# A change to a kernel

A Trainium2 kernel in raw Bass for eight cores. Each change is traced through the code before it is run; then its result is given, and at the end why.

## The inputs

From the reference program:

~~~python
kernel_name = 'mk_prb_d1_jaxref_1024_a08d0b'
def setup_inputs(seed: int = 0):
    np.random.seed(seed)
    _w = jnp.asarray
    def _L0_attn_setup():
        import jax, jax.numpy as jnp
        import numpy as np
        NUM_HEADS = 16
        PAD_ID = 0.0
        key = jax.random.key(seed)
        ks = jax.random.split(key, 9)
        B, T, C = (2, 2048, 1024)
        x = jax.random.normal(ks[0], (B, T, C), dtype=jnp.float32)
        lim = (6.0 / (C + C)) ** 0.5
        def w(k):
            return jax.random.uniform(k, (C, C), dtype=jnp.float32, minval=-lim, maxval=lim)
        def b(k):
            return jax.random.uniform(k, (C,), dtype=jnp.float32)
        return {'x': x, 'wq_w': w(ks[1]), 'wq_b': b(ks[2]), 'wk_w': w(ks[3]), 'wk_b': b(ks[4]), 'wv_w': w(ks[5]), 'wv_b': b(ks[6]), 'wo_w': w(ks[7]), 'wo_b': b(ks[8])}
    _L0_attn_in = _L0_attn_setup()
    def _L0_ffn_setup():
        import jax, jax.numpy as jnp
        import numpy as np
        B, S, D_MODEL, D_HIDDEN = (4, 2048, 1024, 4096)
        def act_quant(x):
            scale = 127.0 / jnp.clip(jnp.max(jnp.abs(x), axis=-1, keepdims=True), 1e-05)
            return jnp.clip(jnp.round(x * scale), -128, 127) / scale
        def weight_quant(w):
            scale = 1.0 / jnp.clip(jnp.mean(jnp.abs(w)), 1e-05)
            return jnp.clip(jnp.round(w * scale), -1, 1) / scale
        def bit_linear(x, w):
            xq = x + jax.lax.stop_gradient(act_quant(x) - x)
            wq = w + jax.lax.stop_gradient(weight_quant(w) - w)
            return jnp.einsum('bsd,hd->bsh', xq, wq)
        def depthwise_conv1d(x_bcl, w, b):
            y = jax.lax.conv_general_dilated(x_bcl, w, window_strides=(1,), padding=[(1, 1)], dimension_numbers=('NCH', 'OIH', 'NCH'), feature_group_count=x_bcl.shape[1])
            return y + b[None, :, None]
        key = jax.random.key(seed)
        ks = jax.random.split(key, 5)
        lim1 = 1.0 / np.sqrt(D_MODEL)
        lim2 = 1.0 / np.sqrt(D_HIDDEN)
        limc = 1.0 / np.sqrt(3.0)
        return {'x': jax.random.normal(ks[0], (B, S, D_MODEL), dtype=jnp.float32), 'w1': jax.random.uniform(ks[1], (D_HIDDEN, D_MODEL), jnp.float32, -lim1, lim1), 'conv_w': jax.random.uniform(ks[2], (D_HIDDEN, 1, 3), jnp.float32, -limc, limc), 'conv_b': jax.random.uniform(ks[3], (D_HIDDEN,), jnp.float32, -limc, limc), 'w2': jax.random.uniform(ks[4], (D_MODEL, D_HIDDEN), jnp.float32, -lim2, lim2)}
    _L0_ffn_in = _L0_ffn_setup()
    _d = {
        "L0_attn_x": _L0_attn_in["x"],
        "L0_attn_wq_w": _L0_attn_in["wq_w"],
        "L0_attn_wq_b": _L0_attn_in["wq_b"],
        "L0_attn_wk_w": _L0_attn_in["wk_w"],
        "L0_attn_wk_b": _L0_attn_in["wk_b"],
        "L0_attn_wv_w": _L0_attn_in["wv_w"],
        "L0_attn_wv_b": _L0_attn_in["wv_b"],
        "L0_attn_wo_w": _L0_attn_in["wo_w"],
        "L0_attn_wo_b": _L0_attn_in["wo_b"],
        "L0_ffn_w1": _L0_ffn_in["w1"],
        "L0_ffn_conv_w": _L0_ffn_in["conv_w"],
        "L0_ffn_conv_b": _L0_ffn_in["conv_b"],
        "L0_ffn_w2": _L0_ffn_in["w2"],
    }
    _x0 = _d["L0_attn_x"]
    _d["L0_attn_x"] = jax.random.normal(jax.random.fold_in(jax.random.key(seed), 1), (8, 2048, 1024), dtype=_x0.dtype)
    del _x0
    return _d
~~~

## The kernel

This version passes the check below. Parts that the changes do not touch are left out, as marked.

~~~python
import numpy as np
import ml_dtypes
from contextlib import ExitStack
import concourse.bass as bass
import concourse.mybir as mybir
from concourse.bass_utils import run_bass_kernel_spmd
from concourse.alu_op_type import AluOpType as OP
F32 = mybir.dt.float32
BF16 = mybir.dt.bfloat16
FP8 = mybir.dt.float8e4
AF = mybir.ActivationFunctionType
AX = mybir.AxisListType.X
T, C, H, DH, DF = 2048, 1024, 16, 64, 4096
NT = T // 128
NCH = C // 128
NJC = DF // 128
NHP = H // 2
QB = 512
NQB = T // QB
TBS = 512
NTB = T // TBS
M32 = 12582912.0
M64 = 6755399441055744.0
EPS = 1e-5
B0 = 20.0
W1CH = 32
W2CH = 32
NP = 5
NB1 = 4
def _build():
    nc = bass.Bass("TRN2", target_bir_lowering=False)
    def din(name, shape, dt=F32):
        return nc.dram_tensor(name, list(shape), dt, kind="ExternalInput").ap()
    x_d = din("x", (T, C))
    wq_d = din("wq_t", (8, 128, 1024)); wk_d = din("wk_t", (8, 128, 1024))
    wv_d = din("wv_t", (4, 128, 2048)); wo_d = din("wo_t", (C, C))
    w1_d = din("w1_t", (C, DF)); w2_d = din("w2_t", (DF, C))
    cw_d = din("cw", (128, 96)); cb_d = din("cb", (128, 32))
    bq_d = din("bq", (128, 8)); bk_d = din("bk", (128, 8))
    bv_d = din("bv", (128, 8)); bob_d = din("bob", (128, C))
# ... lines 41 to 43 left out
    out_d = nc.dram_tensor("out", [T, C], F32, kind="ExternalOutput").ap()
    w1q_d = nc.dram_tensor("w1q_stage", [NJC // 2, 128, 2048], FP8, kind="Internal").ap()
    w2q_d = nc.dram_tensor("w2q_stage", [NJC // 2, 128, 2048], FP8, kind="Internal").ap()
    res_d = nc.dram_tensor("res_stage", [T, C], F32, kind="Internal").ap()
    st = ExitStack()
    E = st.enter_context
    semn, cnt = {}, {}
    def sem(name):
        if name not in semn:
            semn[name] = E(nc.semaphore(name))
            cnt[name] = 0
        return semn[name]
    def inc(name, by=1):
        sem(name); cnt[name] += by
        return cnt[name]
    def val(name):
        sem(name); return cnt[name]
    identf = E(nc.sbuf_tensor("identf_s", [128, 128], F32))
    identb = E(nc.sbuf_tensor("identb_s", [128, 128], BF16))
    ones128 = E(nc.sbuf_tensor("ones128_s", [128, 128], F32))
    bqc = E(nc.sbuf_tensor("bqc", [128, 8], F32))
    bkc = E(nc.sbuf_tensor("bkc", [128, 8], F32))
    bvc = E(nc.sbuf_tensor("bvc", [128, 8], F32))
    cws = E(nc.sbuf_tensor("cws", [128, 96], F32))
    cwe = E(nc.sbuf_tensor("cwe_s", [128, 192], F32))
    cbc = E(nc.sbuf_tensor("cbc", [128, 32], F32))
    meff = E(nc.sbuf_tensor("meff", [128, 1], F32))
    meffneg = E(nc.sbuf_tensor("meffneg", [128, 1], F32))
    keep = E(nc.sbuf_tensor("keep", [128, 16], F32))
    negm = E(nc.sbuf_tensor("negm", [128, 16], F32))
    rstd = E(nc.sbuf_tensor("rstd", [128, 16], F32))
    mvar = E(nc.sbuf_tensor("mvar", [128, 2 * 16], F32))
    mvv = mvar.ap().rearrange("p (t k) -> p t k", k=2)
    vpe = E(nc.sbuf_tensor("vpe", [128, 16], F32))
    mhalf = E(nc.sbuf_tensor("mhalf", [128, 1], F32))
    shc = E(nc.sbuf_tensor("shc", [128, 16], F32))
    bst = E(nc.sbuf_tensor("bst", [128, 2 * 12], F32))
    wsum = E(nc.sbuf_tensor("wsum", [128, 2 * 32], F32))
    sw = E(nc.sbuf_tensor("sw", [128, 2], F32))
    mw = E(nc.sbuf_tensor("mw", [128, 2], F32))
    tiny = E(nc.sbuf_tensor("tiny", [128, 16], F32))
    mx4 = E(nc.sbuf_tensor("mx4", [128, 4], F32))
    rc4 = E(nc.sbuf_tensor("rc4", [128, 4], F32))
    rden = E(nc.sbuf_tensor("rden", [128, 8], F32))
    xqT = E(nc.sbuf_tensor("xqT", [128, NCH * 2048], BF16))
    xqTv = xqT.ap().rearrange("p (c t) -> p c t", c=NCH)
    att = ExitStack()
    A = att.enter_context
    xnT = A(nc.sbuf_tensor("xnT", [128, NCH * 2048], BF16))
    xnTv = xnT.ap().rearrange("p (c t) -> p c t", c=NCH)
    wv_sb = A(nc.sbuf_tensor("wv_sb", [128, 2 * 4096], BF16))
    wqk = A(nc.sbuf_tensor("wqk", [128, 4 * 1024], BF16))
    g_xh = nc.sbuf_tensor("xhead", [128, 8 * 1024], F32); xh = g_xh.__enter__()
    g_xh.__exit__(None, None, None)
    ctx = A(nc.sbuf_tensor("ctx", [128, NCH * 2048], BF16))
    ctxv = ctx.ap().rearrange("p (c t) -> p c t", c=NCH)
    strm = A(nc.sbuf_tensor("strm", [128, 4 * 1024], F32))
    g_z8 = nc.sbuf_tensor("z8", [128, 4 * 1024], FP8); z8 = g_z8.__enter__()
    g_z8.__exit__(None, None, None)
    qbuf = A(nc.sbuf_tensor("qbuf", [128, 2 * 1024], BF16))
    kT = A(nc.sbuf_tensor("kroll", [128, 2 * 2048], BF16))
    kTv = kT.ap().rearrange("p (s t) -> p s t", s=2)
    qT = A(nc.sbuf_tensor("qT", [128, 4 * 512], BF16))
    v_sb = A(nc.sbuf_tensor("v_sb", [128, NT * H * 65], BF16))
    v_v = v_sb.ap().rearrange("p (t h d) -> p t h d", t=NT, h=H)
    probs = A(nc.sbuf_tensor("probs", [128, NP * 1024], BF16))
    cn = A(nc.sbuf_tensor("cn", [128, 2 * 512], BF16))
    cnv = cn.ap().rearrange("p (s q d) -> p s q d", s=2, q=4)
    psV = A(nc.psum_tensor("psV", [128, 1024], F32))
    psQ = A(nc.psum_tensor("psQ", [128, 1024], F32))
    psS = A(nc.psum_tensor("psS", [128, 2048], F32))
    blk = E(nc.Block())
    def on(engname, fn):
        getattr(blk, engname)(fn)
    def w_src(ch):
        if ch < W1CH:
            r, h = ch // 4, ch % 4
            return w1_d[r * 128:(r + 1) * 128, h * 1024:(h + 1) * 1024]
        return w2_d[(ch - W1CH) * 128:(ch - W1CH + 1) * 128, :]
    NW = W1CH + W2CH
    NIT = NHP * NQB
    NSTEP = NIT * NT
    HS = NT - 6
    jobs = []
    head_after = {4: [("k", 0, 0)], 8: [("k", 0, 1)], 12: [("k", 0, 2)], 16: [("k", 0, 3)],
                  5: [("q", 0, 0)], 14: [("q", 1, 0)]}
    V_AT = (5, 6, 6, 7, 7, 8, 9, 9, 10, 10, 11, 12, 13, 14, 15, 16)
    for ti in range(NT):
        head_after.setdefault(V_AT[ti], []).append(("v", ti, 0))
    head_after = {i: head_after.get(i, []) for i in range(NT + 1)}
    for i in range(1, NT + 1):
        jobs += head_after[i]
    strm_items = []
    for n in range(NT):
        strm_items += [("w", ch) for ch in range(4 * n, 4 * n + 4)] + [("x", n)]
    strm_items.insert(strm_items.index(("x", NT - 1)), ("m", 0))
    strm_items += [("gap", 0)] + [("z", ch) for ch in range(NW)]
    part_us = {"w": [1.2], "x": [0.9, 1.2, 0.5, 1.8], "m": [0.3], "gap": [14.0],
               "z": [0.8, 0.8, 0.9]}
    evac_us = {"k": 0.75, "q": 0.75, "v": 0.5, "m": 1.0}
    norm_us = 1.3
    n_pieces = {"k": 8, "q": 8, "v": 8, "m": 1}
    last_piece = {k: n - 1 for k, n in n_pieces.items()}
    piece_cost = {"k": 1.0, "q": 1.0, "v": 0.55, "m": 0.5}
    evac_steps = {"k": 2, "q": 2, "v": 2, "m": 2}
    cap_full = [1.2, 2.4, 2.4, 0.6, 0.6] + [1.8] * 11
    cap_less = [1.0, 2.0, 2.0, 0.4, 0.4] + [1.2] * 11
    due = {}
    for it in range(NIT):
        hp, s0 = it // NQB, it * NT
        big = [("v", (2 * it + m) % NT, 1 + (2 * it + m) // NT) for m in range(2)
               if 2 * it + m < 3 * NT]
        if hp < NHP - 1:
            big.insert(0, ("k", hp + 1, it % NQB))
        if it < NIT - 2:
            big.insert(1 if it >= 4 else 0, ("q", it + 2, 0))
        for m, job in enumerate(big):
            due[job] = max(HS + 1, s0 + (0, 4, 8, 10)[m])
    def place_jobs():
        pieces = {i: [] for i in range(NSTEP)}
        wait_list = sorted(due, key=lambda jb: due[jb])
        free_at, last = [HS + 2, HS + 2], 1
        cur, nxt, credit = None, 0, 0
        for step in range(HS, NSTEP):
            cap = cap_full if step < 25 * NT else cap_less
            credit = min(credit + cap[step % NT], 2.3)
            while credit > 0.3:
                ready = [jb for jb in wait_list if due[jb] <= step]
                small = [jb for jb in ready if jb[0] == "m"]
                big = [jb for jb in ready if jb[0] in "kqv"]
                free = [b for b in (1 - last, last) if free_at[b] <= step]
                if cur is not None and small and n_pieces[cur[0]] - nxt >= 3 and (
                        free_at[1 - bank[cur]] <= step):
                    job, p, b = small[0], 0, 1 - bank[cur]
                elif cur is not None:
                    job, p, b = cur, nxt, bank[cur]
                elif free and ready:
                    job, p, b = (big or small)[0], 0, free[0]
                else:
                    break
                if p == 0:
                    wait_list.remove(job)
                    bank[job] = last = b
                pieces[step].append((job, p))
                credit -= piece_cost[job[0]]
                if p == n_pieces[job[0]] - 1:
                    free_at[b] = step + evac_steps[job[0]]
                    cur = None if job == cur else cur
                else:
                    cur, nxt = job, p + 1
        assert cur is None and not wait_list, (cur, wait_list)
        return pieces
    bank = {j: n % 2 for n, j in enumerate(jobs)}
    step_pieces = place_jobs()
    room = []
    for i in range(NSTEP):
        used = sum(evac_us[j[0]] for j, p in step_pieces[i] if p == last_piece[j[0]])
        used += norm_us if i % NT == 1 and i >= NT else 0
        room.append(1.1 - used)
    room_at, acc = [], 0.0
    for i in range(NSTEP):
        acc = max(0.0, acc + room[i]) if HS + 2 <= i < NSTEP - 40 else acc
        room_at.append(max(acc, room_at[-1] if i else 0.0))
    total_us = sum(sum(part_us[k]) for k, _ in strm_items)
    step_strm = {i: [] for i in range(NSTEP)}
    ready_m = 0
    acc = 0.0
    for kind, n in strm_items:
        for part, us in enumerate(part_us[kind]):
            pos = acc / total_us * room_at[-1]
            i = next(i for i in range(NSTEP) if room_at[i] > pos)
            if kind != "gap":
                step_strm[i].append((kind, n, part))
            if kind == "m":
                ready_m = i
            acc += us
    due[("m", 0, 0)] = ready_m + 4
    step_pieces = place_jobs()
    first_z = min(i for i in range(NSTEP) for e in step_strm[i] if e[0] == "z")
    done_at = {jb: step for step in range(NSTEP) for jb, p in step_pieces[step]}
    assert done_at[("m", 0, 0)] < first_z
    assert all(done_at[("q", it, 0)] < it * NT - 2 for it in range(2, NIT))
    assert all(done_at[("k", hp, b)] < hp * 64 + 4 * b - 2 for hp in range(1, NHP) for b in range(4))
    assert all(done_at[("v", ti, q)] < q * 128 + ti - 1 for q in range(1, 4) for ti in range(NT))
    step_jobs = {i: [j for j, p in step_pieces[i] if p == last_piece[j[0]]] for i in range(NSTEP)}
    for i in range(NSTEP):
        jobs += step_jobs[i]
    bank[("t", NIT - 1, 0)] = 1 - bank[jobs[-1]]
    jobs.append(("t", NIT - 1, 0))
    jidx = {j: n for n, j in enumerate(jobs)}
    prev_in_bank = {j: max((n for n, e in enumerate(jobs[:jidx[j]]) if bank[e] == bank[j]),
                           default=None) for j in jobs}
    NJOB = len(jobs)
    J_QKV = max(n for n, j in enumerate(jobs) if j[0] in "kqv") + 1
    T_DMA = 16 * (NT // 2)
    pv_at = {i: [] for i in range(HS, NSTEP + 1)}
    for g in range(HS - 1, NSTEP):
        late = {0: 2, 1: 1, 2: 1}.get(g % NT, 0)
        pv_at[g + 1 + late].append(g)
    def slot(j):
        n = bank[j]
        return psQ[:, n * 512:(n + 1) * 512]
    loads = [e for e in strm_items if e[0] in "wxz"]
    lidx = {e: n for n, e in enumerate(loads)}
    def strm_slot(e):
        b = lidx[e] % 4
        return strm[:, b * 1024:(b + 1) * 1024]
    def a_sync(q):
        for i in range(NT):
            b = i % 8
            if i >= 8:
# ... lines 255 to 270 left out
        def strm_load(n):
            kind, m = loads[n]
            b = n % 4
            if n >= 4:
                q.wait_ge(sem("sm_done"), n - 3)
            src = x_d[m * 128:(m + 1) * 128, :] if kind == "x" else w_src(m)
            q.dma_start(out=strm[:, b * 1024:(b + 1) * 1024],
                        in_=src).then_inc(sem(f"sm_l{b}"), 16)
            if n >= 4 and loads[n - 4][0] == "z":
                z_store(loads[n - 4][1])
        def xq_turn(n):
            q.wait_ge(sem("xq_w"), n + 1)
            q.dma_start_transpose(out=xqTv[:, :, n * 128:(n + 1) * 128],
                                  in_=qbuf[:, (n % 2) * 1024:(n % 2 + 1) * 1024]
                                  ).then_inc(sem(f"xq_t{n % 2}"), 16)
        def ctx_turn(it):
            hp, qb = it // NQB, it % NQB
            q.wait_ge(sem("cn_w"), 2 * (it + 1))
            q.dma_start_transpose(
                out=ctxv[:, hp, qb * 512:(qb + 1) * 512].rearrange("p (j t) -> p j t", j=4),
                in_=cn[:, (it % 2) * 512:(it % 2 + 1) * 512]
            ).then_inc(sem(f"ctx_t{it % 2}"), 16)
        for n in range(4):
            strm_load(n)
        for i in range(HS, NSTEP):
            it, st_ = divmod(i, NT)
            if st_ == 1 and 1 <= it:
                ctx_turn(it - 1)
            for kind, n, part in step_strm[i]:
                if part == len(part_us[kind]) - 1 and kind in "wxz":
                    if lidx[(kind, n)] + 4 < len(loads):
                        strm_load(lidx[(kind, n)] + 4)
# ... lines 303 to 307 left out
    WQST = 16 * (NW // 4)
    def a_gload(g):
# ... lines 310 to 342 left out
        for it in range(NIT - 1):
# ... lines 344 to 347 left out
            if qb == 1 and hp + 2 < NHP:
                o = (hp % 2) * 2048
                g.wait_ge(sem("pq_pe"), jidx[("k", hp, 3)] + 1)
                g.wait_ge(sem("pq_pe"), jidx[("q", 4 * hp + 3, 0)] + 1)
                g.dma_start(out=wqk[:, o + 1024:o + 2048], in_=wk_d[hp + 2]).then_inc(
                    sem(f"wk_l{hp % 2}"), 16)
# ... lines 354 to 357 left out
    def a_scalar_consts(s):
        s.dma_start(out=identb[:], in_=idb_d[:]).then_inc(sem("cstb"), 16)
        for dst, src in [(bqc[:], bq_d[:]), (bkc[:], bk_d[:])]:
            s.dma_start(out=dst, in_=src).then_inc(sem("cstq"), 16)
    on("scalar", a_scalar_consts)
    CST = 16 * 6
    def a_scalar(s):
        def tile_evac(i):
            for half in range(2):
                n = 2 * i + half
                s.wait_ge(sem("ln_t"), n + 1)
                s.activation(out=xnTv[:, 4 * half:4 * half + 4, i * 128:(i + 1) * 128],
                             in_=psS[:, 1024 + half * 512:1536 + half * 512].rearrange(
                                 "p (c t) -> p c t", c=4),
                             func=AF.Identity).then_inc(sem("ln_e"), 1)
        def exps(i):
            s.wait_ge(sem("p_s"), i + 1)
            if i >= NP:
                s.wait_ge(sem("p_pv"), i - NP + 1)
            b = 0 if i < HS else i % 2
            s.activation(out=probs[:, (i % NP) * 1024:(i % NP + 1) * 1024],
                         in_=psS[:, b * 1024:(b + 1) * 1024],
                         func=AF.Exp, scale=0.125, bias=-B0).then_inc(sem("p_e"), 1)
# ... lines 381 to 389 left out
    def a_tensor(t):
        t.wait_ge(sem("cstb"), 16)
        def tile_transpose(i):
            t.wait_ge(sem("ln_x"), i + 1)
            b = i % 2
            for half in range(2):
                if i >= 1:
                    t.wait_ge(sem("ln_e"), 2 * i + half - 1)
                for j in range(4):
                    c = 4 * half + j
                    o = 1024 + half * 512 + j * 128
                    mm = t.matmul(psS[:, o:o + 128],
                                  qbuf[:, b * 1024 + c * 128:b * 1024 + (c + 1) * 128],
                                  identb[:], start=True, stop=True)
                mm.then_inc(sem("ln_t"), 1)
        def piece(job, p):
            kind, a, b = job
            if p == 0 and prev_in_bank[job] is not None:
                t.wait_ge(sem("pq_ev"), prev_in_bank[job] + 1)
            ps = slot(job)
            if kind == "k":
                if p == 0:
                    t.wait_ge(sem(f"wk_l{a % 2}"), 16 * (a // 2 + 1))
                    if a == 0:
                        t.wait_ge(sem("ln_e"), 8 * (b + 1))
                o = (a % 2) * 2048 + 1024 + p * 128
                mm = t.matmul(ps, wqk[:, o:o + 128], xnTv[:, p, b * 512:(b + 1) * 512],
                              start=(p == 0), stop=(p == 7))
            elif kind == "q":
                hp, qb = a // NQB, a % NQB
                if p == 0:
                    t.wait_ge(sem(f"wq_l{hp % 2}"), 16 * (hp // 2 + 1))
                    if hp == 0:
                        t.wait_ge(sem("ln_e"), 8 * (qb + 1))
                o = (hp % 2) * 2048 + p * 128
                mm = t.matmul(ps, wqk[:, o:o + 128], xnTv[:, p, qb * 512:(qb + 1) * 512],
                              start=(p == 0), stop=(p == 7))
            elif kind == "v":
                if p == 0:
                    t.wait_ge(sem(f"wv_l{b}"), 16)
                    if b == 0:
                        t.wait_ge(sem("ln_e"), 2 * (a + 1))
                mm = t.matmul(ps[:, 0:256], xnTv[:, p, a * 128:(a + 1) * 128],
                              wv_sb[:, b * 2048 + p * 256:b * 2048 + (p + 1) * 256],
                              start=(p == 0), stop=(p == 7))
            else:
                t.wait_ge(sem("ws_r"), 1)
                mm = t.matmul(ps[:, 0:2], ones128[:], tiny[:, 2:4], start=True, stop=True)
            if p == last_piece[kind]:
                mm.then_inc(sem("pq_pe"), 1)
        def scores(g):
            it, kc = divmod(g, NT)
            hp = it // NQB
            if 1 <= g < HS:
                t.wait_ge(sem("p_e"), g)
            elif g == HS:
                t.wait_ge(sem("ln_e"), 2 * NT)
                t.wait_ge(sem("p_e"), HS)
            elif g > HS:
                t.wait_ge(sem("p_e"), g - 1)
            b = 0 if g < HS else g % 2
            if kc == 0:
                t.wait_ge(sem("pq_ev"), jidx[("q", it, 0)] + 1)
            if it % NQB == 0 and kc % 4 == 0:
                t.wait_ge(sem("pq_ev"), jidx[("k", hp, kc // 4)] + 1)
            for hh in range(2):
                rows = slice(64 * hh, 64 * hh + 64)
                mm = t.matmul(psS[:, b * 1024 + hh * 512:b * 1024 + (hh + 1) * 512],
                              kTv[rows, hp % 2, kc * 128:(kc + 1) * 128],
                              qT[rows, (it % 4) * 512:(it % 4 + 1) * 512],
                              start=True, stop=True)
            mm.then_inc(sem("p_s"), 1)
        def pv(g):
            it, kc = divmod(g, NT)
            hp = it // NQB
            t.wait_ge(sem("p_e"), g + 1)
            if it % NQB == 0:
                t.wait_ge(sem("pq_ev"), jidx[("v", kc, hp // 2)] + 1)
            for hh in range(2):
                if kc == 0 and it >= 1:
                    t.wait_ge(sem("cn_w"), 2 * (it - 1) + hh + 1)
                for qt in range(4):
                    o = (g % NP) * 1024 + hh * 512 + qt * 128
                    mm = t.matmul(psV[:, hh * 512 + qt * 65:hh * 512 + (qt + 1) * 65],
                                  probs[:, o:o + 128], v_v[:, kc, 2 * hp + hh, :],
                                  start=(kc == 0 and qt == 0), stop=(kc == NT - 1),
                                  skip_group_check=True)
            mm.then_inc(sem("p_pv"), 1)
        for i in range(NT + 1):
            if i < NT:
                tile_transpose(i)
            if i >= 8:
                pv(i - 8)
            for job in head_after[i]:
                for p in range(8):
                    piece(job, p)
            if i >= 6:
                scores(i - 6)
        for i in range(HS, NSTEP):
            if i + 1 < NSTEP:
                scores(i + 1)
            for job, p in step_pieces[i]:
                piece(job, p)
            for g in pv_at[i]:
                pv(g)
        for g in pv_at[NSTEP]:
            pv(g)
    on("tensor", a_tensor)
    def a_vector(v):
        v.memset(tiny[:, 4:5], 1.0).then_inc(sem("p0v"), 1)
        v.wait_ge(sem("p0v"), 1)
        v.tensor_scalar(tiny[:, 0:1], tiny[:, 4:5], 2.0 ** -30, 1.0,
                        OP.add, OP.subtract).then_inc(sem("p0v"), 1)
        v.wait_ge(sem("p0v"), 2)
        v.tensor_scalar(tiny[:, 1:2], tiny[:, 0:1], 2.0 ** 30, None,
                        OP.mult).then_inc(sem("p0v"), 1)
        v.wait_ge(sem("p0v"), 3)
        v.tensor_scalar(meff[:], tiny[:, 1:2], M64, M32,
                        OP.mult, OP.add).then_inc(sem("p0v"), 1)
# ... lines 509 to 512 left out
        def dep(instr):
            instr.then_inc(sem("dv"), 1)
            dv[0] += 1
        def stats(i):
            b = i % 8
            c = lambda j, k: bst[:, (i % 2) * 12 + j:(i % 2) * 12 + k]
            xt = xh[:, b * 1024:(b + 1) * 1024]
            v.wait_ge(sem(f"x_l{b}"), 16 * (i // 8 + 1))
            v.bn_stats(c(0, 6), xt[:, 0:512])
            dep(v.bn_stats(c(6, 12), xt[:, 512:1024]))
            v.wait_ge(sem("dv"), dv[0])
            dep(v.bn_aggr(mvar[:, 2 * i:2 * i + 2], c(0, 12)))
            v.wait_ge(sem("dv"), dv[0])
            v.tensor_scalar(keep[:, i:i + 1], xt[:, 0:1], mvar[:, 2 * i:2 * i + 1], 0.0,
                            OP.subtract, OP.not_equal).then_inc(sem("ln_v"), 1)
        def evac(job):
            kind, a, b = job
            ps = slot(job)
            v.wait_ge(sem("pq_pe"), jidx[job] + 1)
            if kind == "k":
                if a >= 2:
                    v.wait_ge(sem("p_s"), 64 * (a - 1))
                v.tensor_scalar(kTv[:, a % 2, b * 512:(b + 1) * 512], ps, bkc[:, a:a + 1], None,
                                OP.add).then_inc(sem("pq_ev"), 1)
            elif kind == "q":
                hp, o = a // NQB, (a % 4) * 512
                if a >= 4:
                    v.wait_ge(sem("p_s"), NT * (a - 3))
                v.tensor_scalar(qT[:, o:o + 512], ps, bqc[:, hp:hp + 1], None,
                                OP.add).then_inc(sem("pq_ev"), 1)
            elif kind == "v":
                ev = v.tensor_scalar(v_v[:, a, 4 * b:4 * b + 4, 0:64],
                                ps[:, 0:256].rearrange("p (h d) -> p h d", h=4),
                                keep[:, a:a + 1], None, OP.mult)
                if b == 0:
                    v.tensor_copy(v_v[:, a, :, 64:65],
                                  keep[:, a:a + 1].unsqueeze(1).to_broadcast([128, H, 1])
                                  ).then_inc(sem("pq_ev"), 1)
                else:
                    ev.then_inc(sem("pq_ev"), 1)
            elif kind == "t":
                hp, qb = a // NQB, a % NQB
                v.tensor_scalar(ctxv[:, hp, qb * 512:(qb + 1) * 512], ps, bvc[:, hp:hp + 1], None,
                                OP.add).then_inc(sem("pq_ev"), 1)
            else:
                v.tensor_scalar(mw[:], ps[:, 0:2], 1.0 / (C * DF), 1e-5,
                                OP.mult, OP.max).then_inc(sem("pq_ev"), 1)
                v.wait_ge(sem("pq_ev"), jidx[job] + 1)
                v.reciprocal(sw[:], mw[:])
                v.tensor_scalar(cws[:], cws[:], mw[:, 0:1], None, OP.mult)
                v.tensor_scalar(cwe[:], cwe[:], mw[:, 0:1], None,
                                OP.mult).then_inc(sem("wmv"), 1)
        def norm(it):
            s2 = it % 2
            v.wait_ge(sem("p_pv"), NT * (it + 1))
            if it >= 2:
                v.wait_ge(sem(f"ctx_t{it % 2}"), 16 * (it // 2))
            dep(v.reciprocal(rden[:].rearrange("p (h q) -> p h q", h=2),
                             psV.ap().rearrange("p (h c) -> p h c", h=2)[:, :, 64:260:65]))
            for hh in range(2):
                acc_v = psV[:, hh * 512:hh * 512 + 260].rearrange("p (q d) -> p q d", q=4)
                v.wait_ge(sem("dv"), dv[0])
                v.tensor_tensor(cnv[:, s2, :, hh * 64:(hh + 1) * 64], acc_v[:, :, 0:64],
                                rden[:, 4 * hh:4 * hh + 4].unsqueeze(2).to_broadcast([128, 4, 64]),
                                OP.mult).then_inc(sem("cn_w"), 1)
        def strm_wait(e):
            n = lidx[e]
            v.wait_ge(sem(f"sm_l{n % 4}"), 16 * (n // 4 + 1))
        def strm_task(kind, n, part):
            if kind == "w":
                strm_wait((kind, n))
                v.reduce_sum(wsum[:, n:n + 1], strm_slot((kind, n)), axis=AX,
                             apply_absolute_value=True).then_inc(sem("sm_done"), 1)
            elif kind == "x":
                xt = strm_slot((kind, n))
                if part == 0:
                    strm_wait((kind, n))
                    v.tensor_scalar(xt, xt, negm[:, n:n + 1], rstd[:, n:n + 1],
                                    OP.add, OP.mult).then_inc(sem("xq_a"), 1)
                elif part == 1:
                    v.wait_ge(sem("xq_a"), 2 * n + 1)
                    dep(v.reduce_max(tiny[:, 5:6], xt, axis=AX, apply_absolute_value=True))
                elif part == 2:
                    v.wait_ge(sem("dv"), dv[0])
                    dep(v.tensor_scalar(tiny[:, 7:8], tiny[:, 5:6], 1e-5, 1.0 / 127.0,
                                        OP.max, OP.mult))
                    v.wait_ge(sem("dv"), dv[0])
                    dep(v.reciprocal(tiny[:, 9:10], tiny[:, 7:8]))
                else:
                    v.wait_ge(sem("dv"), dv[0])
                    v.tensor_scalar(xt, xt, tiny[:, 9:10], meff[:, 0:1],
                                    OP.mult, OP.add).then_inc(sem("xq_a"), 1)
                    v.wait_ge(sem("xq_a"), 2 * n + 2)
                    if n < 2:
                        v.wait_ge(sem("ln_t"), 2 * NT)
                    else:
                        v.wait_ge(sem(f"xq_t{n % 2}"), 16 * (n // 2))
                    xqv = v.tensor_scalar(qbuf[:, (n % 2) * 1024:(n % 2 + 1) * 1024], xt,
                                          meffneg[:, 0:1], tiny[:, 7:8], OP.add, OP.mult)
                    xqv.then_inc(sem("xq_w"), 1)
                    v.engine_nop().then_inc(sem("sm_done"), 1)
            elif kind == "m":
                v.wait_ge(sem("sm_done"), lidx[("w", NW - 1)] + 1)
                v.reduce_sum(tiny[:, 2:3], wsum[:, 0:W1CH], axis=AX)
                v.reduce_sum(tiny[:, 3:4], wsum[:, W1CH:NW], axis=AX).then_inc(sem("ws_r"), 1)
            else:
                wt = strm_slot((kind, n))
                if part == 0:
                    strm_wait((kind, n))
                    v.wait_ge(sem("wmv"), 1)
                    sc = sw[:, 0:1] if n < W1CH else sw[:, 1:2]
                    v.tensor_scalar(wt, wt, sc, 1.0, OP.mult, OP.min).then_inc(sem("wz"), 1)
                elif part == 1:
                    v.wait_ge(sem("wz"), 2 * n + 1)
                    v.tensor_scalar(wt, wt, -1.0, meff[:, 0:1],
                                    OP.max, OP.add).then_inc(sem("wz"), 1)
                else:
                    v.wait_ge(sem("wz"), 2 * n + 2)
                    if n < 4:
                        v.wait_ge(sem("xq_t0"), T_DMA)
                        v.wait_ge(sem("xq_t1"), T_DMA)
                    else:
                        v.wait_ge(sem(f"wqst{n % 4}"), 16 * (n // 4))
                    v.tensor_scalar(z8[:, (n % 4) * 1024:(n % 4 + 1) * 1024], wt,
                                    meffneg[:, 0:1], None, OP.add, saturate=False).then_inc(
                                        sem("wqv"), 1)
                    v.engine_nop().then_inc(sem("sm_done"), 1)
        for i in range(NT + 4):
            if i < NT:
                stats(i)
            if i == 3:
                v.wait_ge(sem("cstq"), 16 * 2)
            if 3 <= i:
                for job in head_after[i - 3]:
                    evac(job)
        v.wait_ge(sem("cst"), CST)
        for i in range(HS, NSTEP):
            it, s = divmod(i, NT)
            if s == 1 and it >= 1:
                norm(it - 1)
            for kind, n, part in step_strm[i]:
                strm_task(kind, n, part)
            for job in step_jobs[i]:
                evac(job)
        norm(NIT - 1)
        evac(("t", NIT - 1, 0))
    on("vector", a_vector)
    att.close()
    psA = E(nc.psum_tensor("psA", [128, 2048], F32))
    psC = E(nc.psum_tensor("psC", [128, 1536], F32))
    psX = E(nc.psum_tensor("psX", [128, 512], F32))
    NHR = 52
    NHQ = 4
    NB2 = 6
    LAG = 7
    LAG_END = 10
    NPAIR = (NTB - 1) * NJC
    NM2 = NPAIR + NJC
    R_END = NPAIR - LAG_END
    step_at, nr = {}, 0
    for g in range(NJC + LAG, NTB * NJC):
        if g // NJC < NTB - 1 or g % NJC not in (25, 27, 29):
            step_at[g] = nr
            nr += 1
    assert nr == R_END
    step_at[NTB * NJC] = R_END
    NPT = 12
    m1_after = [range(2 + (5 * ti + 1) // 2, 2 + (5 * ti + 6) // 2) for ti in range(NPT)]
    assert m1_after[NPT - 1].stop == NJC
    g_wo = nc.sbuf_tensor("wo_bf", [128, 8 * 1024], BF16); wo_bf = g_wo.__enter__()
    g_wo.__exit__(None, None, None)
    hq = E(nc.sbuf_tensor("hq", [128, NHQ * 512], BF16))
    w2q_sb = E(nc.sbuf_tensor("w2q_sb", [128, NB2 * 2048], FP8))
    xarea = E(nc.sbuf_tensor("xarea", [128, 4 * 1024], F32))
# ... lines 687 to 689 left out
    w1q_sb = E(nc.sbuf_tensor("w1q_sb", [128, NB1 * 2048], FP8))
    ab = E(nc.sbuf_tensor("ab", [128, 4 * 512], F32))
    u_sb = E(nc.sbuf_tensor("u_sb", [128, 3 * 512], F32))
    shb_sb = E(nc.sbuf_tensor("shb_sb", [128, 512], F32))
    h_act = E(nc.sbuf_tensor("h_act", [128, NHR * 512], F32))
    amw = E(nc.sbuf_tensor("amw", [128, 2 * 512], F32))
    dg = amw[:, 512:1024]
    edge = E(nc.sbuf_tensor("edge", [128, NJC * 6], F32))
    def mbank(g):
        return psC[:, (g % 3) * 512:(g % 3) * 512 + 512]
    def gbank(k, j):
        if k == 2 * NTB - 1:
            return psX[:, 0:512] if j == 3 else psC[:, j * 512:(j + 1) * 512]
        return psA[:, j * 512:(j + 1) * 512]
    def h_slot(g):
        return (g + 16) % NHR
    def h_unit(r):
        if r >= NPAIR:
            o = h_slot(r) * 512
            return h_act[:, o:o + 512]
        tb, half, p = r // 32, (r % 32) // 16, r % 16
        o = h_slot(tb * NJC + 2 * p) * 512
        return h_act[:, o:o + 1024].rearrange("p (j t) -> p j t", j=2)[
            :, :, half * 256:(half + 1) * 256]
    def shb_unit(r):
        if r >= NPAIR:
            return shb_sb[:]
        half = (r % 32) // 16
        return shb_sb[:, half * 256:(half + 1) * 256].unsqueeze(1).to_broadcast([128, 2, 256])
    def hq_unit(r):
        o = (r % NHQ) * 512
        if r >= NPAIR:
            return hq[:, o:o + 512]
        return hq[:, o:o + 512].rearrange("p (j t) -> p j t", j=2)
    def w2_load_of(r):
        return r if r < NPAIR else NPAIR + (r - NPAIR) // 2
    def w2_step_after(n):
        return n + 1 if n < NPAIR else NPAIR + 2 * (n - NPAIR) + 2
    NW2 = NPAIR + NJC // 2
    def p5_gload(g):
        g.wait_ge(sem("pq_pe"), J_QKV)
        for cc in range(NCH):
            g.dma_start(out=wo_bf[:, cc * 1024:(cc + 1) * 1024],
                        in_=wo_d[cc * 128:(cc + 1) * 128, :]).then_inc(sem("pj_wo"), 16)
            inc("pj_wo", 16)
    on("gpsimd", a_gload)
    PJWO = val("pj_wo")
    def p5_gpsimd(g):
# ... lines 738 to 744 left out
        for r in range(NM2):
            g.wait_ge(sem("f_chs"), min(r // NJC, NTB - 1) + 1)
            if r >= 2:
                g.wait_ge(sem("f_q"), r - 1)
            g.tensor_tensor(h_unit(r), h_unit(r), shb_unit(r), OP.mult).then_inc(sem("f_qa"), 1)
    on("gpsimd", p5_gpsimd)
    def p5_scalar(s):
# ... lines 752 to 780 left out
        def silu_one(tb, jc):
            g = tb * NJC + jc
            s.wait_ge(sem("f_cv"), g + 1)
            if g >= NHR:
                tp, jp = divmod(g - NHR, NJC)
                s.wait_ge(sem("f_q"), 32 * tp + 16 + jp // 2 + 1)
            o = h_slot(g) * 512
            s.activation(out=h_act[:, o:o + 512], in_=u_sb[:, (g % 3) * 512:(g % 3 + 1) * 512],
                         func=AF.Silu, bias=cbc[:, jc:jc + 1]).then_inc(sem("f_si"), 1)
        def abs_one(tb, jc):
            g = tb * NJC + jc
            s.wait_ge(sem("f_si"), g + 1)
            if g >= 4:
                s.wait_ge(sem("f_am"), g // 2 - 1)
            o = h_slot(g) * 512
            s.activation(out=ab[:, (g % 4) * 512:(g % 4 + 1) * 512], in_=h_act[:, o:o + 512],
                         func=AF.Abs).then_inc(sem("f_ab"), 1)
        def scale_rows(tb):
            s.wait_ge(sem("f_chb"), tb + 1)
            if tb >= 1:
                s.wait_ge(sem("f_qa"), tb * NJC)
            s.activation(out=shb_sb[:], in_=psX[:, 0:512],
                         func=AF.Identity).then_inc(sem("f_chs"), 1)
        NG = NTB * NJC
# ... lines 805 to 816 left out
    def p5_tensor(t):
        def proj(ti):
            for co in range(2):
                n = ti * 2 + co
                if n >= 4:
                    t.wait_ge(sem("pj_ev"), n - 3)
                for cc in range(NCH):
                    mm = t.matmul(psA[:, (n % 4) * 512:(n % 4) * 512 + 512],
                                  ctxv[:, cc, ti * 128:(ti + 1) * 128],
                                  wo_bf[:, cc * 1024 + co * 512:cc * 1024 + (co + 1) * 512],
                                  start=(cc == 0), stop=(cc == NCH - 1))
                mm.then_inc(sem("pj_o"), 1)
# ... lines 829 to 850 left out
        def mm2_one(k, r, j, jc, col):
            o = (r % NHQ) * 512 + col
            w = (w2_load_of(r) % NB2) * 2048 + (jc % 2) * 1024 + (j % 2) * 512
            return t.matmul(gbank(k, j), hq[:, o:o + 128], w2q_sb[:, w:w + 512],
                            start=(jc == 0), stop=(jc == NJC - 1))
        def w2_wait(r):
            n = w2_load_of(r)
            t.wait_ge(sem(f"f_w2l{n % NB2}"), 16 * (n // NB2 + 1))
# ... lines 859 to 875 left out
        def chain_max(tb):
            t.wait_ge(sem("f_cha"), tb + 1)
            if tb >= 1:
                t.wait_ge(sem("f_chs"), tb)
            for j in range(4):
                mm = t.transpose(psX[:, j * 128:(j + 1) * 128],
                                 amw[:, j * 128:(j + 1) * 128], identf[:])
            mm.then_inc(sem("f_cht"), 1)
        def chain_rows(tb):
            t.wait_ge(sem("f_chd"), 4 * (tb + 1))
            for j in range(4):
                mm = t.matmul(psX[:, j * 128:(j + 1) * 128], ones128[:],
                              dg[:, j * 128:(j + 1) * 128], start=True, stop=True)
            mm.then_inc(sem("f_chb"), 1)
        t.wait_ge(sem("p_e"), NSTEP)
        t.wait_ge(sem("xq_t0"), T_DMA)
        t.wait_ge(sem("xq_t1"), T_DMA)
        mm1(0, 0)
        j_t = ("t", NIT - 1, 0)
        t.wait_ge(sem("pq_ev"), jidx[j_t] - 1)
        t.wait_ge(sem("cn_w"), 2 * NIT)
        for j in range(4):
            mm = t.matmul(slot(j_t)[:, j * 128:(j + 1) * 128], cnv[:, (NIT - 1) % 2, j, :],
                          identb[:], start=True, stop=True)
        mm.then_inc(sem("pq_pe"), 1)
        mm1(0, 1)
        t.wait_ge(sem("pq_ev"), NJOB)
        t.wait_ge(sem("ctx_b"), NIT - 1)
        t.wait_ge(sem("pj_wo"), PJWO)
# ... lines 905 to 966 left out
        def evac(ti):
            b = ti % 3
            for co in range(2):
                n = ti * 2 + co
                v.wait_ge(sem("pj_o"), n + 1)
                v.wait_ge(sem("pj_xb"), ti + 1)
                dst = xb[:, b * 1024 + co * 512:b * 1024 + (co + 1) * 512]
                v.tensor_tensor(dst, psA[:, (n % 4) * 512:(n % 4) * 512 + 512], dst,
                                OP.add).then_inc(sem("pj_ev"), 1)
        def conv(tb, jc):
            g = tb * NJC + jc
            ub = g % 3
            ps = mbank(g)
            ua = u_sb[:, ub * 512:(ub + 1) * 512]
            v.wait_ge(sem("f_c1"), g + 1)
            v.scalar_tensor_tensor(ua[:, 1:512], ps[:, 0:511], cws[:, jc * 3:jc * 3 + 1],
                                   ua[:, 1:512], OP.mult, OP.add).then_inc(sem("f_o2"), 1)
            v.wait_ge(sem("f_o2"), g + 1)
            v.scalar_tensor_tensor(ua[:, 0:511], ps[:, 1:512], cws[:, jc * 3 + 2:jc * 3 + 3],
                                   ua[:, 0:511], OP.mult, OP.add).then_inc(sem("f_cv"), 1)
        def amax(tb, p):
            n = tb * 16 + p
            v.wait_ge(sem("f_ab"), 2 * n + 2)
            pair = ab[:, (n % 2) * 1024:(n % 2 + 1) * 1024]
            if p == 0:
                if tb >= 1:
                    v.wait_ge(sem("f_chb"), tb)
                v.tensor_copy(amw[:], pair).then_inc(sem("f_am"), 1)
            else:
                v.wait_ge(sem("f_am"), n)
                v.tensor_tensor(amw[:], amw[:], pair, OP.max).then_inc(sem("f_am"), 1)
        def amax_fold(tb):
            v.wait_ge(sem("f_am"), 16 * tb + 16)
            v.tensor_tensor(amw[:, 0:512], amw[:, 0:512], amw[:, 512:1024],
                            OP.max).then_inc(sem("f_cha"), 1)
# ... lines 1002 to 1015 left out
        def rnd(r):
            v.wait_ge(sem("f_qa"), r + 1)
            if r >= NHQ:
                v.wait_ge(sem("f_m2"), r - NHQ + 1)
            v.tensor_scalar(hq_unit(r), h_unit(r), meff[:, 0:1], meffneg[:, 0:1],
                            OP.add, OP.add).then_inc(sem("f_q"), 1)
# ... lines 1022 to 1037 left out
        def edges(jc):
            v.wait_ge(sem("f_m1"), jc + 1)
            v.tensor_tensor(edge[:, jc * 6:jc * 6 + 6], psX[:, jc * 6:jc * 6 + 6],
                            cwe[:, jc * 6:jc * 6 + 6], OP.mult).then_inc(sem("f_e"), 1)
# ... lines 1042 to 1087 left out
        def x_load(ti):
            b = ti % 3
            if ti >= 3:
                q.wait_ge(sem(f"pj_st{b}"), 16 * (ti // 3))
            q.dma_start(out=xb[:, b * 1024:(b + 1) * 1024],
                        in_=x_d[ti * 128:(ti + 1) * 128, :]).then_inc(sem(f"pj_xl{b}"), 16)
        def res_store(ti):
            b = ti % 3
            q.wait_ge(sem("pj_ev"), 2 * ti + 2)
            q.dma_start(out=res_d[ti * 128:(ti + 1) * 128, :],
                        in_=xb[:, b * 1024:(b + 1) * 1024]).then_inc(sem(f"pj_st{b}"), 16)
            inc(f"pj_st{b}", 16)
        def w1_load(n):
            b = n % NB1
            if n >= NB1:
                q.wait_ge(sem("f_m1"), 2 * (n - NB1) + 2)
            q.dma_start(out=w1q_sb[:, b * 2048:(b + 1) * 2048],
                        in_=w1q_d[n % (NJC // 2)]).then_inc(sem(f"f_w1l{b}"), 16)
        def w2_load(n):
            if n >= NB2:
                q.wait_ge(sem("f_m2"), w2_step_after(n - NB2))
            q.dma_start(out=w2q_sb[:, (n % NB2) * 2048:(n % NB2 + 1) * 2048],
                        in_=w2q_d[n % 16]).then_inc(sem(f"f_w2l{n % NB2}"), 16)
        def xr_load(k):
            for m in range(2):
                b = (k % 2) * 2 + m
                if k >= 2:
                    q.wait_ge(sem(f"f_st{b}"), 16 * (k // 2))
                ti = 2 * k + m
                q.dma_start(out=xo[:, b * 1024:(b + 1) * 1024],
                            in_=res_d[ti * 128:(ti + 1) * 128, :]).then_inc(sem(f"f_xl{b}"), 16)
        def out_store(k):
            for m in range(2):
                b = (k % 2) * 2 + m
                ti = 2 * k + m
                q.wait_ge(sem("f_fin"), 4 * k + 2 * m + 2)
                q.dma_start(out=out_d[ti * 128:(ti + 1) * 128, :],
                            in_=xo[:, b * 1024:(b + 1) * 1024]).then_inc(sem(f"f_st{b}"), 16)
                inc(f"f_st{b}", 16)
# ... lines 1127 to 1179 left out
_NC_CACHE = [None]
def kernel(L0_attn_x, L0_attn_wq_w, L0_attn_wq_b, L0_attn_wk_w, L0_attn_wk_b,
# ... lines 1182 to 1185 left out
    def colswizzle(w, nb, bw):
        wt = np.asarray(w, dtype=np.float32).T
        return np.ascontiguousarray(
            wt.reshape(8, 128, nb, bw).transpose(2, 1, 0, 3).reshape(nb, 128, 8 * bw))
# ... lines 1190 to 1201 left out
    cwe = f32(np.tile(cw.reshape(128, 32, 3)[:, :, (0, 2)], (1, 1, 3)).reshape(128, 192))
# ... lines 1203 to 1217 left out
~~~

## The check

Each version is built for the chip and then run in the instruction-level simulator with its race detector on. The run must end, and the outputs must be finite and agree with the reference within bounds. A version can fail by a data race, a semaphore race, a deadlock, NaN or inf, wrong values, a read of memory that it has not written, or a refusal by the build. The simulator fills memory that was never written with NaN and refuses most reads of bytes that still belong to an earlier tile.

## Change 1, to the kernel above

~~~diff
--- before.py
+++ after.py
@@ -25,7 +25,7 @@
 B0 = 20.0
 W1CH = 32
 W2CH = 32
-NP = 5
+NP = 6
 NB1 = 4
 def _build():
     nc = bass.Bass("TRN2", target_bir_lowering=False)
@@ -138,16 +138,16 @@
         strm_items += [("w", ch) for ch in range(4 * n, 4 * n + 4)] + [("x", n)]
     strm_items.insert(strm_items.index(("x", NT - 1)), ("m", 0))
     strm_items += [("gap", 0)] + [("z", ch) for ch in range(NW)]
-    part_us = {"w": [1.2], "x": [0.9, 1.2, 0.5, 1.8], "m": [0.3], "gap": [14.0],
+    part_us = {"w": [1.4], "x": [0.9, 1.2, 0.5, 1.8], "m": [0.3], "gap": [14.0],
                "z": [0.8, 0.8, 0.9]}
     evac_us = {"k": 0.75, "q": 0.75, "v": 0.5, "m": 1.0}
     norm_us = 1.3
     n_pieces = {"k": 8, "q": 8, "v": 8, "m": 1}
     last_piece = {k: n - 1 for k, n in n_pieces.items()}
-    piece_cost = {"k": 1.0, "q": 1.0, "v": 0.55, "m": 0.5}
+    piece_cost = {"k": 1.0, "q": 1.0, "v": 0.5, "m": 0.5}
     evac_steps = {"k": 2, "q": 2, "v": 2, "m": 2}
-    cap_full = [1.2, 2.4, 2.4, 0.6, 0.6] + [1.8] * 11
-    cap_less = [1.0, 2.0, 2.0, 0.4, 0.4] + [1.2] * 11
+    cap_full = [3.3, 5.3, 0.7] + [3.3] * 5
+    cap_less = [2.2, 3.4, 0.5] + [2.2] * 5
     due = {}
     for it in range(NIT):
         hp, s0 = it // NQB, it * NT
@@ -164,9 +164,9 @@
         wait_list = sorted(due, key=lambda jb: due[jb])
         free_at, last = [HS + 2, HS + 2], 1
         cur, nxt, credit = None, 0, 0
-        for step in range(HS, NSTEP):
-            cap = cap_full if step < 25 * NT else cap_less
-            credit = min(credit + cap[step % NT], 2.3)
+        for step in range(HS, NSTEP, 2):
+            cap = (cap_full if step < 25 * NT else cap_less)[step % NT // 2]
+            credit = min(credit + cap, cap + 0.6)
             while credit > 0.3:
                 ready = [jb for jb in wait_list if due[jb] <= step]
                 small = [jb for jb in ready if jb[0] == "m"]
@@ -198,7 +198,7 @@
     room = []
     for i in range(NSTEP):
         used = sum(evac_us[j[0]] for j, p in step_pieces[i] if p == last_piece[j[0]])
-        used += norm_us if i % NT == 1 and i >= NT else 0
+        used += norm_us if i % NT == 0 and i >= NT else 0
         room.append(1.1 - used)
     room_at, acc = [], 0.0
     for i in range(NSTEP):
@@ -236,10 +236,12 @@
     NJOB = len(jobs)
     J_QKV = max(n for n, j in enumerate(jobs) if j[0] in "kqv") + 1
     T_DMA = 16 * (NT // 2)
-    pv_at = {i: [] for i in range(HS, NSTEP + 1)}
-    for g in range(HS - 1, NSTEP):
-        late = {0: 2, 1: 1, 2: 1}.get(g % NT, 0)
-        pv_at[g + 1 + late].append(g)
+    pv_rows, pv_full = {}, {}
+    for n in range(HS // 2 + 1, NSTEP // 2):
+        g = 2 * n
+        lag = {2: (), 4: (4, 2)}.get(g % NT, (2,))
+        pv_rows[n] = [g - d for d in lag if g - d > HS - 1]
+        pv_full[n] = [g - d + 1 for d in lag if g - d + 1 > HS - 1]
     def slot(j):
         n = bank[j]
         return psQ[:, n * 512:(n + 1) * 512]
@@ -459,41 +461,66 @@
                               qT[rows, (it % 4) * 512:(it % 4 + 1) * 512],
                               start=True, stop=True)
             mm.then_inc(sem("p_s"), 1)
-        def pv(g):
+        def pv_waits(g):
             it, kc = divmod(g, NT)
-            hp = it // NQB
             t.wait_ge(sem("p_e"), g + 1)
             if it % NQB == 0:
-                t.wait_ge(sem("pq_ev"), jidx[("v", kc, hp // 2)] + 1)
+                t.wait_ge(sem("pq_ev"), jidx[("v", kc, it // NQB // 2)] + 1)
+            if kc == 0 and it >= 1:
+                t.wait_ge(sem("cn_w"), 2 * it)
+        def pv_one(g, rows, hh, qt, first):
+            it, kc = divmod(g, NT)
+            o = (g % NP) * 1024 + hh * 512 + qt * 128
+            return t.matmul(psV[:, hh * 512 + qt * 65:hh * 512 + (qt + 1) * 65],
+                            probs[rows, o:o + 128], v_v[rows, kc, 2 * (it // NQB) + hh, :],
+                            start=(kc == 0 and qt == 0 and first), stop=(kc == NT - 1),
+                            skip_group_check=True)
+        def pv_half(g, cross, second):
+            if not second:
+                pv_waits(g)
+            for qt in range(4):
+                for rg in range(2):
+                    mm = pv_one(g, slice(64 * rg, 64 * rg + 64), rg ^ cross, qt, not second)
+            return mm
+        def pv_whole(g):
+            pv_waits(g)
             for hh in range(2):
-                if kc == 0 and it >= 1:
-                    t.wait_ge(sem("cn_w"), 2 * (it - 1) + hh + 1)
                 for qt in range(4):
-                    o = (g % NP) * 1024 + hh * 512 + qt * 128
-                    mm = t.matmul(psV[:, hh * 512 + qt * 65:hh * 512 + (qt + 1) * 65],
-                                  probs[:, o:o + 128], v_v[:, kc, 2 * hp + hh, :],
-                                  start=(kc == 0 and qt == 0), stop=(kc == NT - 1),
-                                  skip_group_check=True)
+                    mm = pv_one(g, slice(0, 128), hh, qt, True)
             mm.then_inc(sem("p_pv"), 1)
         for i in range(NT + 1):
             if i < NT:
                 tile_transpose(i)
             if i >= 8:
-                pv(i - 8)
+                pv_whole(i - 8)
             for job in head_after[i]:
                 for p in range(8):
                     piece(job, p)
             if i >= 6:
                 scores(i - 6)
-        for i in range(HS, NSTEP):
-            if i + 1 < NSTEP:
-                scores(i + 1)
-            for job, p in step_pieces[i]:
+        scores(HS + 1)
+        pv_whole(HS - 1)
+        for job, p in step_pieces[HS]:
+            piece(job, p)
+        halves = 0
+        for n in range(HS // 2 + 1, NSTEP // 2):
+            scores(2 * n)
+            for g in pv_rows[n]:
+                mm = pv_half(g, halves % 2, False)
+            if pv_rows[n]:
+                mm.then_inc(sem("pv_h"), 1)
+                halves += 1
+            scores(2 * n + 1)
+            if pv_rows[n]:
+                t.wait_ge(sem("pv_h"), halves)
+            for g in pv_rows[n]:
+                pv_half(g, halves % 2, True).then_inc(sem("p_pv"), 1)
+            for g in pv_full[n]:
+                pv_whole(g)
+            for job, p in step_pieces[2 * n]:
                 piece(job, p)
-            for g in pv_at[i]:
-                pv(g)
-        for g in pv_at[NSTEP]:
-            pv(g)
+        pv_whole(NSTEP - 2)
+        pv_whole(NSTEP - 1)
     on("tensor", a_tensor)
     def a_vector(v):
         v.memset(tiny[:, 4:5], 1.0).then_inc(sem("p0v"), 1)
@@ -648,10 +675,10 @@
         v.wait_ge(sem("cst"), CST)
         for i in range(HS, NSTEP):
             it, s = divmod(i, NT)
-            if s == 1 and it >= 1:
-                norm(it - 1)
             for kind, n, part in step_strm[i]:
                 strm_task(kind, n, part)
+            if s == 0 and it >= 1:
+                norm(it - 1)
             for job in step_jobs[i]:
                 evac(job)
         norm(NIT - 1)
~~~

### Trace

1. The hunks, in order.
 - `NP = 6`: `probs` grows to 6 x 2048 bytes per partition, `cn` moves up 2048 bytes, and the slot index `% NP` and the wait `i - NP + 1` change.
 - `part_us`, `piece_cost`, `cap_full`, `cap_less`: build-time schedule numbers.
 - `place_jobs` walks even steps only, with 8 caps per iteration.
 - `room`: the norm cost moves to `i % NT == 0`.
 - `pv_at` becomes `pv_rows` and `pv_full`.
 - Tensor queue: `pv` becomes `pv_half` (64-row matmuls, banks crossed, new semaphore `pv_h`) and `pv_whole`; the main loop goes by pairs.
 - Vector queue: `norm(it-1)` moves from s=1 before the stream tasks to s=0 after them.

2. SBUF space. Large tensors in the attention phase: xqT, xnT and ctx 98304 (xhead shares ctx's bytes), wv_sb 16384, wqk 8192, strm 16384, qbuf 4096 (z8 shares it), kT 8192, qT 4096, v_sb 33280, probs 12288, cn 2048: 203264. The small ones add about 3228, giving 206492. The usable size is about 208 KiB, 212992. Some 6500 bytes remain, enough for padding.

3. Does moving `cn` break the overlay with the second phase? From the base of `xnT`: probs 156160-168448, cn slot 0 168448-169472, slot 1 169472-170496. In the second phase: wo_bf/hq/w2q_sb end at 16384, xarea 32768, w1q_sb 40960, ab 49152, u_sb 55296, shb_sb 57344, h_act 163840, amw 167936, edge 168704. So `edge` now covers the tail of probs slot 5 and the first 256 bytes of cn slot 0.
 - Slot 5 is last read by pv(509), before `norm(31)`, which waits p_pv 512 on the vector queue that later writes `edge`.
 - cn slot 0 is last read by the DMA of `ctx_turn(30)`. The touched floats are 128 and up, so jc 21 and later. `edges(21)` waits `f_m1` 22; only mm1(0,0) and mm1(0,1) precede the tensor wait `t.wait_ge(sem("ctx_b"), NIT - 1)`. The increment of ctx_b is in the unprinted part of a_gload, but proj's reads of ctx already rest on it. This closes as far as printed lines go.

4. Is every pv(g) issued once? Head: pv_whole(0..8); then pv_whole(9). n=6 (g=12): rows [10], full [11]. n=8 (g=16): 14, 15. n=9 (g=18): none. n=10 (g=20): rows [16,18], full [17,19]. n=11 (g=22): 20, 21. n=255 (g=510): 508, 509. Then 510 and 511. All covered. Scores: the head ends with scores(10), scores(11) follows, then 12..511 in pairs.

5. The p_pv count goes out of order at g=20: 16, 18, 17, 19. Can exps overwrite a slot too early? exps(23) writes the slot of 17 and waits p_pv 18, which pv(18) supplies while pv(17) is still pending. But exps(23) also waits p_s 24, and scores(23) sits in n=11, after pv_whole(17) on the tensor queue. TensorE matmuls complete in program order according to the Trainium skill, so p_s 24 implies that pv(17) is finished. exps(22) waits 17, met by pv(16), its true predecessor.
 `norm(it)` waits 16(it+1); at g%16==0 the pair (14,15) closes the iteration before anything of the next, so that count is exact.

6. Accumulation in psV, two banks, one per hh. With halves%2=c the first half sends rows 0-63 to bank c and rows 64-127 to bank 1-c; then `halves += 1`, and the second half uses the other cross. Bank c receives rows 0-63 then 64-127; bank 1-c the reverse. Both complete.
 At kc=0, `start=(kc == 0 and qt == 0 and first)` fires for qt 0 in each bank once, in the first half only, clearing the bank's bits over all four quadrants; qt 1..3 find clear bits and overwrite. The second half has first=False and adds. pv(18)'s first half comes after pv(16)'s, so it adds too. `stop` falls on kc=15, always odd, always whole.

7. Row tiles in one bank. The skill warns that two TensorE writes from different row tiles into one bank collide if concurrent. Inside a half, rows 0-63 and 64-127 always go to different banks, also across [16,18]. Between halves the mapping flips, and `t.wait_ge(sem("pv_h"), halves)` waits for the last matmul of the first half, hence all of it. The next pair's first half takes `halves % 2`, the same cross as the preceding second half, so a bank keeps its row group there.
 What of second half to pv_whole without a wait? The whole matmul uses all rows, including those of the preceding tiles. The measured collision is for row tiles of one tiling mode; for a 64-row tile followed by a full one the Trainium skill does not say. This is the residual risk, and the same holds from pv_whole to the next half, with scores between.

8. Operands: probs[rows] and v_v[rows] start together at 0 or 64, K=64, output 128 partitions x 65; scores already uses 64-row operands. Legal.

9. Deadlock over exps, scores and pv? scores(20) waits p_e 19, so exps(18), which needs p_pv 13; 16 have been issued. scores(21) waits exps(19), needing 14. pv half of 18 waits p_e 19, already met by scores(20); full 19 waits p_e 20, met by scores(21). No cycle.

10. Deadlock over norm? PE at n=8it+2 waits cn_w 2it. norm(it-1) at i=16it needs p_pv 16it, issued in n=8it before that step's pieces. Pieces from step 16it+2 on can wait for evacuations that follow this norm, which is fed already.
 Sync: `ctx_turn(it-1)` at i=16it+1 waits cn_w 2it; stream tasks at 16it use loads queued four items earlier, at steps up to 16it. No cycle.
 PE does not write psV between the close of an iteration and cn_w 2it, so norm's reads meet no write.

11. Builder's asserts. Full caps total 3.3+5.3+0.7+16.5=25.8 per iteration against k 8, q 8, two v at 4 each: 24. The backlog from the short first iteration is under one iteration. v(15,3) is due at 378 and must finish before 398; q(2) from step 12 needs 8 credits and ends near 16, below 30. Later 17.1 against 16. Pieces fall only on even steps, which is all the tensor loop reads; HS=10 and free_at=step+2 agree with the stride. The gap of 14.0 us spans around 20 steps, leaving m room before first_z. The exact placement was not run through by hand, but the margins are wide.

12. Moved norm and `dv`: parts 2 and 3 of x wait on `dv[0]` as it stands, including norm's increments, so rden and tiny stay ordered.

13. Forecast. No fault follows from the printed lines. The riskiest new access is the crossed 64-row write into psV; `t.wait_ge(sem("pv_h"), halves)` with the toggled cross closes it, leaving only the mode switch to pv_whole as possible bank conflict, and the schedule asserts as a smaller doubt. A pass is expected.

Verdict before the run: it passes the check (chance of passing: 77 in 100).

### Result

The version passed the check. It also gave the right result on a Trainium2 chip.

## Why change 1 passed

A near version failed with a data race:

~~~text
PsumBankConflict: PSUM bank conflict (core 0): PE WRITE(psV) and the earlier PE WRITE(psV) both use PSUM bank 0, partitions 0-31, and nothing orders them: the earlier instruction is PE instruction #428 and engine PE is only synchronized with PE instructions through #418. PSUM collision: two Tensor Engine matmuls from different row tiles (stationary operands at SBUF partitions 64 and 0, tiling mode 64x128) write the same PSUM bank quadrant (partitions 0-127 and 0-127) without ordering. The PE array runs different row tiles of one tiling mode concurrently; on trn2 this is NRT error 1004 (PSUM_COLLISION) at 4 or more fp32 columns per matmul and silently wrong sums at 1-2 columns.
[cut]
~~~

From that version to this one:

~~~diff
--- before.py
+++ after.py
@@ -476,10 +476,10 @@
                             start=(kc == 0 and qt == 0 and first), stop=(kc == NT - 1),
                             skip_group_check=True)
-        def pv_half(g, cross):
-            if not cross:
+        def pv_half(g, cross, second):
+            if not second:
                 pv_waits(g)
             for qt in range(4):
                 for rg in range(2):
-                    mm = pv_one(g, slice(64 * rg, 64 * rg + 64), rg ^ cross, qt, not cross)
+                    mm = pv_one(g, slice(64 * rg, 64 * rg + 64), rg ^ cross, qt, not second)
             return mm
         def pv_whole(g):
@@ -507,5 +507,5 @@
             scores(2 * n)
             for g in pv_rows[n]:
-                mm = pv_half(g, 0)
+                mm = pv_half(g, halves % 2, False)
             if pv_rows[n]:
                 mm.then_inc(sem("pv_h"), 1)
@@ -515,5 +515,5 @@
                 t.wait_ge(sem("pv_h"), halves)
             for g in pv_rows[n]:
-                pv_half(g, 1).then_inc(sem("p_pv"), 1)
+                pv_half(g, halves % 2, True).then_inc(sem("p_pv"), 1)
             for g in pv_full[n]:
                 pv_whole(g)
~~~

The version was most easily broken where one pair's second half meets the next pair's first half. `pv_half` sends 64-row tiles at partitions 0 and 64 to psV's two banks, by `rg ^ cross`.

In the near version every first half used `pv_half(g, 0)`: rows 0-63 to bank 0 and rows 64-127 to bank 1. Every second half used `pv_half(g, 1)`: rows 64-127 to bank 0. The wait on `pv_h` orders a first half before its own second half. Within an iteration nothing ordered that second half before the next first half, where rows 0-63 return to bank 0. The message gives bank 0, psV and operands at partitions 64 and 0, and its numbers name the pair. Counted from 1, the head issues 398 matmuls, `scores(11)` 2, `pv_whole(9)` 8 and `scores(12)` 2; step 10 has no pieces, since every job is due at 11 or later. So `pv_half(10, 0)` ends at #418, which increments `pv_h`, and after `scores(13)` `pv_half(10, 1)` ends at #428, a write of rows 64-127 to bank 0. The earlier write is therefore the end of a second half, and the write from partition 0 is in the next first half, `pv_half(12, 0)`. `pv_whole(11)`, job pieces and `scores(14)` stood between the two halves, and the detector did not count them as ordering: it had PE synchronized only through #418.

Here the first half takes `halves % 2`, then `halves += 1`, and the second half takes the toggled value. The next first half takes that same value, so each bank keeps its row group across the unwaited boundary. It changes row group only at `t.wait_ge(sem("pv_h"), halves)`.

The rule comes from the message and the Trainium skill's PSUM page: different row tiles of one tiling mode must not write one bank quadrant unordered. Passing `not second` as `first` keeps the clearing start in the first half under either cross.

The trace in hindsight. Step 7 decided it: "a bank keeps its row group there".

Step 2 is false: "The small ones add about 3228, giving 206492". The printed small tensors add to 3612 bytes, giving 206876 and leaving about 6,000 of about 208 KiB; the space check still closes.

Step 3 rested in part on the unprinted ctx_b increment in a_gload and on the unprinted mm1. Step 11 did not run the placement and judged by margins.

The result settles step 7's doubt about a 64-row half next to `pv_whole`: the detector accepted it and the chip gave the right result. It also settles step 11's asserts, since the build went through.

To carry over. When a full-row PSUM accumulation is split into row tiles that swap banks, check the boundary from one group's last half to the next group's first half as well as the swap inside a group: each bank must keep its row tile or have a wait for that last half or an explicit drain there.
